# Mix phase: attention bias add moved to GpSimd and the next block's preparation stages spread earlier and more evenly over the expert loop

A Trainium2 kernel in raw Bass, reviewed for correctness before it was run.

## The reference

~~~python
import numpy as np
import jax
import jax.numpy as jnp
def _softmax(x, axis=-1):
    return jax.nn.softmax(x, axis=axis)
def _gelu(x):
    return jax.nn.gelu(x, approximate=True)
def _silu(x):
    return jax.nn.silu(x)
def _sigmoid(x):
    return jax.nn.sigmoid(x)
def _layernorm(x, axis=-1, eps=1e-05):
    m = jnp.mean(x, axis=axis, keepdims=True)
    v = jnp.var(x, axis=axis, keepdims=True)
    return (x - m) / jnp.sqrt(v + eps)
def _scatter_add(tgt, idx, src, axis=0):
    return tgt.at[idx].add(src)
def _segment_sum(src, seg, n):
    return jax.ops.segment_sum(src, seg, n)
kernel_name = 'mk_xattn_ffn_d1_seqx_r8_6ff82c'
def setup_inputs(seed: int=0):
    np.random.seed(seed)
    _w = jnp.asarray
    def _rec_inputs():
        import jax
        import jax.numpy as jnp
        _rk = jax.random.key(seed)
        x = -0.0002928 + 1 * jax.random.normal(jax.random.fold_in(_rk, 1), (16, 256, 128), jnp.float32)
        _lenS = 256 - jax.random.randint(jax.random.fold_in(_rk, 7), (16,), 0, max(1, 256 // 4) + 1, jnp.int32)
        _lenS2 = 1601 - jax.random.randint(jax.random.fold_in(_rk, 8), (16,), 0, max(1, 1601 // 4) + 1, jnp.int32)
        _ctx_1024P = jax.random.normal(jax.random.fold_in(_rk, 11), (16, 16, 128), jnp.float32)
        _ctx_1024c = jax.random.dirichlet(jax.random.fold_in(_rk, 511), 0.3 * jnp.ones((16,), jnp.float32), (16, 1601))
        _ctx_1024t = jnp.einsum('bsk,bkd->bsd', _ctx_1024c, _ctx_1024P)
        _ctx_1024t = _ctx_1024t * jax.lax.rsqrt(jnp.mean(jnp.square(_ctx_1024t)) + 1e-12) * 0.953939
        ctx_1024 = -1.39393e-06 + 0.999914 * (_ctx_1024t + 0.3 * jax.random.normal(jax.random.fold_in(_rk, 611), (16, 1601, 128), jnp.float32))
        return (x, ctx_1024)
    x, ctx_1024 = _rec_inputs()
    def _L0_xattn_setup():
        import jax, jax.numpy as jnp
        import numpy as np
        DIM = 128
        NUM_HEAD = 16
        DIM_HEAD = DIM // NUM_HEAD
        key = jax.random.key(seed)
        ks = jax.random.split(key, 11)
        B, S = (2, 256)
        s = 1.0 / np.sqrt(DIM)
        return {'query': jax.random.normal(ks[0], (B, S, DIM), jnp.float32), 'key': jax.random.normal(ks[1], (B, S, DIM), jnp.float32), 'value': jax.random.normal(ks[2], (B, S, DIM), jnp.float32), 'wq': jax.random.normal(ks[3], (DIM, DIM), jnp.float32) * s, 'bq': jax.random.normal(ks[4], (DIM,), jnp.float32) * s, 'wk': jax.random.normal(ks[5], (DIM, DIM), jnp.float32) * s, 'bk': jax.random.normal(ks[6], (DIM,), jnp.float32) * s, 'wv': jax.random.normal(ks[7], (DIM, DIM), jnp.float32) * s, 'bv': jax.random.normal(ks[8], (DIM,), jnp.float32) * s, 'wo': jax.random.normal(ks[9], (DIM, DIM), jnp.float32) * s, 'bo': jax.random.normal(ks[10], (DIM,), jnp.float32) * s}
    _L0_xattn_all = _L0_xattn_setup()
    _L0_xattn_in = {k: v for k, v in _L0_xattn_all.items() if k in ('wq', 'bq', 'wk', 'bk', 'wv', 'bv', 'wo', 'bo')}
    del _L0_xattn_all
    def _L0_ffn_setup():
        import jax, jax.numpy as jnp
        import numpy as np
        E = 32
        H = 128
        I = 64
        G = 8
        TKG = 4
        TOPK = 8
        NSH = 2
        SCALE = 2.5
        key = jax.random.key(seed)
        ks = jax.random.split(key, 10)
        s = 0.02
        return {'hidden_states': jax.random.normal(ks[0], (2, 128, H), jnp.float32), 'gate_w': jax.random.normal(ks[1], (E, H), jnp.float32) * s, 'gate_bias': jax.random.normal(ks[2], (E,), jnp.float32) * s, 'w_gate': jax.random.normal(ks[3], (E, I, H), jnp.float32) * s, 'w_up': jax.random.normal(ks[4], (E, I, H), jnp.float32) * s, 'w_down': jax.random.normal(ks[5], (E, H, I), jnp.float32) * s, 'sh_gate': jax.random.normal(ks[6], (I * NSH, H), jnp.float32) * s, 'sh_up': jax.random.normal(ks[7], (I * NSH, H), jnp.float32) * s, 'sh_down': jax.random.normal(ks[8], (H, I * NSH), jnp.float32) * s}
    _L0_ffn_all = _L0_ffn_setup()
    _L0_ffn_in = {k: v for k, v in _L0_ffn_all.items() if k in ('gate_w', 'gate_bias', 'w_gate', 'w_up', 'w_down', 'sh_gate', 'sh_up', 'sh_down')}
    del _L0_ffn_all
    return {'x': x, 'ctx_1024': ctx_1024, 'L0_xattn_wq': _L0_xattn_in['wq'], 'L0_xattn_bq': _L0_xattn_in['bq'], 'L0_xattn_wk': _L0_xattn_in['wk'], 'L0_xattn_bk': _L0_xattn_in['bk'], 'L0_xattn_wv': _L0_xattn_in['wv'], 'L0_xattn_bv': _L0_xattn_in['bv'], 'L0_xattn_wo': _L0_xattn_in['wo'], 'L0_xattn_bo': _L0_xattn_in['bo'], 'L0_ffn_gate_w': _L0_ffn_in['gate_w'], 'L0_ffn_gate_bias': _L0_ffn_in['gate_bias'], 'L0_ffn_w_gate': _L0_ffn_in['w_gate'], 'L0_ffn_w_up': _L0_ffn_in['w_up'], 'L0_ffn_w_down': _L0_ffn_in['w_down'], 'L0_ffn_sh_gate': _L0_ffn_in['sh_gate'], 'L0_ffn_sh_up': _L0_ffn_in['sh_up'], 'L0_ffn_sh_down': _L0_ffn_in['sh_down']}
def reference(x, ctx_1024, L0_xattn_wq, L0_xattn_bq, L0_xattn_wk, L0_xattn_bk, L0_xattn_wv, L0_xattn_bv, L0_xattn_wo, L0_xattn_bo, L0_ffn_gate_w, L0_ffn_gate_bias, L0_ffn_w_gate, L0_ffn_w_up, L0_ffn_w_down, L0_ffn_sh_gate, L0_ffn_sh_up, L0_ffn_sh_down):
    import jax
    import jax.numpy as jnp
    def _L0_xattn_ref(query, key, value, wq, bq, wk, bk, wv, bv, wo, bo):
        import jax, jax.numpy as jnp
        import numpy as np
        DIM = 128
        NUM_HEAD = 16
        DIM_HEAD = DIM // NUM_HEAD
        B, S, _ = query.shape
        def proj(x, w, b):
            y = x @ w.T + b
            return y.reshape(B, -1, NUM_HEAD, DIM_HEAD).transpose(0, 2, 1, 3)
        Q = proj(query, wq, bq).astype(jnp.float32)
        K = proj(key, wk, bk).astype(jnp.float32)
        V = proj(value, wv, bv).astype(jnp.float32)
        energy = jnp.einsum('bhqd,bhkd->bhqk', Q, K) / np.sqrt(DIM_HEAD).astype(np.float32)
        attn = jax.nn.softmax(energy, axis=-1)
        out = jnp.einsum('bhqk,bhkd->bhqd', attn, V)
        out = out.transpose(0, 2, 1, 3).reshape(B, S, DIM)
        return out @ wo.T + bo
    def _L0_ffn_ref(hidden_states, gate_w, gate_bias, w_gate, w_up, w_down, sh_gate, sh_up, sh_down):
        import jax, jax.numpy as jnp
        import numpy as np
        E = 32
        H = 128
        I = 64
        G = 8
        TKG = 4
        TOPK = 8
        NSH = 2
        SCALE = 2.5
        B, S, Hd = hidden_states.shape
        h = hidden_states.reshape(-1, Hd)
        logits = h.astype(jnp.float32) @ gate_w.T
        scores = jax.nn.sigmoid(logits)
        sc = scores + gate_bias
        grp = sc.reshape(-1, G, E // G)
        group_scores = jax.lax.top_k(grp, 2)[0].sum(-1)
        gidx = jax.lax.top_k(group_scores, TKG)[1]
        gmask = jnp.sum(jax.nn.one_hot(gidx, G, dtype=sc.dtype), axis=1)
        smask = jnp.repeat(gmask, E // G, axis=1)
        masked = jnp.where(smask > 0, sc, jnp.zeros_like(sc))
        tki = jax.lax.top_k(masked, TOPK)[1]
        tkw = jnp.take_along_axis(scores, tki, axis=1)
        tkw = tkw / (tkw.sum(-1, keepdims=True) + 1e-20)
        tkw = tkw * SCALE
        combine = (jax.nn.one_hot(tki, E, dtype=tkw.dtype) * tkw[..., None]).sum(1)
        g = jax.nn.silu(jnp.einsum('th,eih->tei', h, w_gate))
        u = jnp.einsum('th,eih->tei', h, w_up)
        routed = jnp.einsum('tei,ehi->th', g * u * combine[:, :, None], w_down)
        sg = jax.nn.silu(h @ sh_gate.T)
        shared = sg * (h @ sh_up.T) @ sh_down.T
        return (routed + shared).reshape(B, S, Hd)
    x = x + _L0_xattn_ref(_layernorm(x, axis=-1), ctx_1024, ctx_1024, L0_xattn_wq, L0_xattn_bq, L0_xattn_wk, L0_xattn_bk, L0_xattn_wv, L0_xattn_bv, L0_xattn_wo, L0_xattn_bo)
    x = x + _L0_ffn_ref(_layernorm(x, axis=-1), L0_ffn_gate_w, L0_ffn_gate_bias, L0_ffn_w_gate, L0_ffn_w_up, L0_ffn_w_down, L0_ffn_sh_gate, L0_ffn_sh_up, L0_ffn_sh_down)
    return x
_drawn_inputs = setup_inputs
def setup_inputs(seed=0):
    import zlib
    import numpy as np
    out = dict(_drawn_inputs(seed))
    spreads = {}
    factors = {'L0_xattn_bq': 3.131,
     'L0_xattn_bk': 8.0,
     'L0_ffn_gate_w': 8.0,
     'L0_ffn_gate_bias': 8.0,
     'L0_ffn_w_gate': 8.0,
     'L0_ffn_w_up': 8.0,
     'L0_ffn_w_down': 8.0,
     'L0_ffn_sh_gate': 8.0,
     'L0_ffn_sh_up': 8.0,
     'L0_ffn_sh_down': 8.0}
    for name, (base, spread) in spreads.items():
        noise = np.random.default_rng([zlib.crc32(name.encode()), seed]).standard_normal(out[name].shape)
        drawn = base * np.exp(spread * noise) if base else spread * noise
        out[name] = jnp.asarray(drawn.astype(out[name].dtype))
    for name, factor in factors.items():
        out[name] = (out[name] * factor).astype(out[name].dtype)
    return out
~~~

## The kernel before

This version passed the check below.

Parts that the change does not touch are left out, as marked.

~~~python
from contextlib import ExitStack
import numpy as np
import concourse.bass as bass
from concourse import mybir
F32 = mybir.dt.float32
BF16 = mybir.dt.bfloat16
ALU = mybir.AluOpType
ACT = mybir.ActivationFunctionType
AX = mybir.AxisListType
P = 128
B, SQ, D = 16, 256, 128
SK = 1601
NH, DH = 16, 8
QB = SQ // P
NC = (SK + P - 1) // P
LAST = SK - (NC - 1) * P
PAIRS = NH // 2
NPAIR = B * PAIRS
COPIES_K = (0, 0, 0, 1, 1, 2)
COPIES_Q = (0, 1, 2, 0, 1, 0)
NCOPY = len(COPIES_K)
ROWS = NCOPY * DH
VW = 32
NE, NI, TOPK, TOPG, NG = 32, 64, 8, 4, 8
EPJ = P // NI
UNITS = NE // EPJ
TB = 512
TT = TB // P
NBLK = B * SQ // TB
EPS = 1e-5
SCALE = 2.5
QSCALE = float(1.0 / np.sqrt(np.float32(DH)))
BANK = 512
REPLACED = -3.3e38
UNMATCHED = -3.0e38
SLOTS = 4
CT = P // VW
KEYS_OF = ((0, 401), (401, 400), (801, 400), (1201, 400))
QUARTERS = len(KEYS_OF)
ALL = UNITS + 1
PIECES = B - 1
PIECE = -(-3 * ALL * P // PIECES)
F32R = mybir.dt.float32r
class Steps:
    def __init__(self, eng, sem, base=0):
        self.eng, self.sem, self.base, self.n = eng, sem, base, 0
    def mark(self, ins):
        ins.then_inc(self.sem, 1)
        self.n += 1
    def wait(self):
        self.eng.wait_ge(self.sem, self.base + self.n)
    def wait_apart(self, passed):
        self.wait()
        self.eng.sem_inc(passed, 1)
def project(nc, io, ke, qe, ve, kx, qx, qm):
    with ExitStack() as ctx:
        sb = lambda name, shape, dt=F32: ctx.enter_context(nc.sbuf_tensor(name, shape, dt))
        sem = lambda name: ctx.enter_context(nc.semaphore(name))
# ... lines 59 to 74 left out
        ps = ctx.enter_context(nc.psum_tensor("ps1", [P, 8 * BANK], F32))
# ... lines 76 to 91 left out
        GROUPS = [range(g, min(g + 4, NC)) for g in range(0, NC, 4)]
        NG4 = len(GROUPS)
        CONSTS = 16 * 7
        STORES = 16 * (2 * NCOPY + 1)
        @block.gpsimd
        def _(pool):
            for s in range(2):
                pool.sem_inc(stored[s], 16)
            for s in range(2):
                nc.gpsimd.memset(vs[:, s], 0.0).then_inc(const_ready, 1)
            nc.gpsimd.memset(eps[:], EPS).then_inc(const_ready, 1)
            pool.wait_ge(const_ready, 3)
            for s in range(2):
                for h in range(2):
                    nc.gpsimd.memset(vs[:, s, :, :, 9 * h + 8:9 * h + 9], 1.0).then_inc(const_ready, 1)
            with pool.Fori(0, B // 2) as i:
                for s in range(2):
                    n = 2 * i + s
                    pool.wait_ge(k_middle, n + 1)
                    nc.gpsimd.tensor_tensor(kp[:, s, 2], kr[:, s], kp[:, s, 1], ALU.subtract).then_inc(k_split, 1)
        @block.sync
        def _(sp):
            xs = io["x"].rearrange("b (t p) d -> b p t d", p=P)
            def load_x(n, s):
                sp.dma_start(xin[:, s], xs[bass.ds(n, 1)].rearrange("a p t d -> p (a t) d")).then_inc(x_in[s], 16)
            def load_ctx(n, s):
                sp.dma_start(ctxt[:, s], io["ctxT"][bass.ds(n, 1)].rearrange("a c k -> (a c) k")).then_inc(ctx_in[s], 16)
# ... lines 119 to 213 left out
        def _(dve):
            dve.sem_inc(k_rest, 1)
            dve.sem_inc(v_ready, 2)
            PER = QB + 1
            step = Steps(dve, dve_step)
            def norm_a(n, s, uses):
                step.base, step.n = PER * n, 0
                dve.wait_ge(x_in[s], 16 * (uses + 1))
                for t in range(QB):
                    step.mark(nc.vector.bn_stats(st[:, s, t], xin[:, s, t]))
                step.wait_apart(passed)
                for t in range(QB):
                    last = nc.vector.bn_aggr(mv[:, s, t], st[:, s, t])
                last.then_inc(var_ready, 1)
            def norm_b(n, s):
                dve.wait_ge(std_ready, n + 1)
                step.mark(nc.vector.reciprocal(rr[:, s], rs[:, s]))
                step.wait()
                for t in range(QB):
                    last = nc.vector.tensor_scalar(xn[:, s, t], xin[:, s, t], mv[:, s, t, 0:1], rr[:, s, t:t + 1], ALU.subtract, ALU.mult)
# ... lines 234 to 244 left out
            def batch(i, s, last=False):
# ... lines 246 to 249 left out
                dve.wait_ge(k_high, n + 1)
                nc.vector.scalar_tensor_tensor(kr[:, s], k_ps, bqk[:, 1:2], kp[:, s, 0], ALU.add, ALU.subtract).then_inc(k_rest, 1)
                if not last:
                    norm_a(n + 1, 1 - s, i + s)
# ... lines 254 to 274 left out
def attend(nc, io, ke, qe, ve, kx, qx, qm, att, wh, wl):
    with ExitStack() as ctx:
        sb = lambda name, shape, dt=F32: ctx.enter_context(nc.sbuf_tensor(name, shape, dt))
        sem = lambda name: ctx.enter_context(nc.semaphore(name))
# ... lines 279 to 291 left out
        ps = ctx.enter_context(nc.psum_tensor("ps2", [P, 8 * BANK], F32))
# ... lines 293 to 303 left out
        evacuated, picked, normalised = sem("evacuated"), sem("picked"), sem("normalised")
        inverted, pool_step, passed = sem("inverted"), sem("pool_step2"), sem("passed2")
        block = ctx.enter_context(nc.Block())
        MU = 4 * QUARTERS
        TURN = 7
        USES = NC + 1
        BODY = PAIRS * USES
        LOOPS = B - 1
        EVAC = 1
        WEIGHS = 2 * (NC // 4) + 1
# ... lines 314 to 317 left out
        def ring(x, body):
            return x % 3, x - 3 if x >= 3 else max(y for y in range(body) if y % 3 == x) - body
        @block.gpsimd
        def _(pool):
            nc.gpsimd.memset(w_all[:, 3 * ALL * P:], 0.0).then_inc(const_ready, 1)
            pool.wait_ge(const_in, 32)
            nc.gpsimd.tensor_copy(identb[:], ident[:]).then_inc(const_ready, 1)
            def split(i, t, step):
                n, _, _ = of(i, t)
                a = t % 2
                pool.wait_ge(neg_ready, n + 1)
                pool.sem_inc(passed, 1)
                step.mark(nc.gpsimd.tensor_copy(neg_parts[:, a, :, 0], neg[:, a]))
                step.wait()
                step.mark(nc.gpsimd.tensor_tensor(neg_rest[:, a], neg[:, a], neg_parts[:, a, :, 0], ALU.subtract))
                step.wait_apart(passed)
                step.mark(nc.gpsimd.tensor_copy(neg_parts[:, a, :, 1], neg_rest[:, a]))
                step.wait()
                nc.gpsimd.tensor_tensor(neg_parts[:, a, :, 2], neg_rest[:, a], neg_parts[:, a, :, 1], ALU.subtract).then_inc(neg_split, 1)
            first = Steps(pool, pool_step)
            split(0, 0, first)
            split(0, 1, first)
            PER = 3 * PAIRS + 1
            pool.wait_ge(w_in, 16 * 6)
            pool.wait_ge(const_ready, 3)
            with pool.Fori(0, LOOPS) as i:
                step = Steps(pool, pool_step, 6 + PER * i)
                for t in range(PAIRS):
                    split(i, t + 2, step)
                    if t == 0:
                        at = bass.ds(i * PIECE, PIECE)
                        step.mark(nc.gpsimd.tensor_copy(wh[:, at], w_all[:, at]))
                    if t == 1:
                        step.wait()
                        nc.gpsimd.tensor_tensor(wl[:, at], w_all[:, at], wh[:, at].bitcast(F32), ALU.subtract)
            i = LOOPS
            step = Steps(pool, pool_step, 6 + PER * i)
            for t in range(PAIRS - 2):
                split(i, t + 2, step)
        @block.sync
        def _(sp):
# ... lines 359 to 363 left out
            def load(i, t):
# ... lines 365 to 372 left out
                sp.dma_start(vx[s][:], vep[at].rearrange("a p w -> (a p) w")).then_inc(loaded[s], 16)
            def store_neg(i, t, first=False):
                n, s, uses = of(i, t)
                if first:
                    sp.wait_ge(exped, 3)
                else:
# ... lines 379 to 384 left out
            for k, (name, shared) in enumerate((("w_gateT", "sh_gateT"), ("w_upT", "sh_upT"), ("w_downT", "sh_downT"))):
                sp.dma_start(w_all[:, k * ALL * P:(k * ALL + UNITS) * P], io[name]).then_inc(w_in, 16)
                sp.dma_start(w_all[:, (k * ALL + UNITS) * P:(k + 1) * ALL * P], io[shared]).then_inc(w_in, 16)
            store_neg(0, 0, first=True)
            with sp.Fori(0, LOOPS) as i:
                for t in range(PAIRS):
# ... lines 391 to 398 left out
        def _(pe):
            for s in range(SLOTS):
                pe.sem_inc(pair_done[s], 1)
            pe.wait_ge(const_in, 32)
            pe.wait_ge(const_ready, 3)
            def max_unit(i, t, u, prologue=False):
# ... lines 405 to 407 left out
                if u == 0:
                    pe.wait_ge(loaded[s], 16 * 7 * (uses + 1))
                if not prologue:
                    pe.wait_ge(max_reduced, 2 * MU + MU * PAIRS * i + before + 1)
                elif x >= 3:
                    pe.wait_ge(max_reduced, x - 2)
                a, w = KEYS_OF[u % QUARTERS]
                q = u // QUARTERS
                nc.tensor.matmul(m_ps[bank][:, 0:w], qm[s][:, q * P:(q + 1) * P], kx[s][:, a:a + w],
                                 start=True, stop=True).then_inc(max_scored, 1)
            def turn_neg(i, t, first=False, none=False):
                n, _, _ = of(i, t)
                bank, before = ring(USES * (t - 1) + TURN, BODY) if not first else (0, None)
                if not first:
                    pe.wait_ge(exped, BODY * i + before + 1 + 3)
                if not none:
                    pe.wait_ge(neg_split, n + 1)
                for u in range(4):
# ... lines 426 to 435 left out
            def weigh(i, t, k):
# ... lines 437 to 440 left out
                for j in range(4):
                    c = min(4 * g + j, NC - 1)
                    if h == 0 and (c < NC - 1 or j == 0):
                        pe.wait_ge(exped, BODY * i + USES * t + use(c) + 1 + 3)
                    w, cols = (P, slice(SQ * h, SQ * h + SQ)) if c < NC - 1 else (LAST, slice(j * P, (j + 1) * P))
# ... lines 446 to 449 left out
            def pick_out(i, t, before=False):
                n, _, _ = of(i, t)
                half, ones, h = 1 - t // CT % 2, t % CT // 2, t % 2
                if t % CT == 0 and not before:
                    pe.wait_ge(evacuated, n + 1)
                if t == CT and not before:
                    pe.wait_ge(normalised, i + 1)
                for j in range(CT):
# ... lines 458 to 462 left out
            ORDER = "SMSMSMMSMOSMSWMSMTMSWMSMSWMSMMSWMSMWWW"
            def pair(i, t, turn=True, ahead=True):
                c = u = k = 0
                for what in ORDER:
                    if what == "S":
                        score(i, t, c)
                        c += 1
                    elif what == "M":
                        if ahead:
                            max_unit(i, t + 2, u)
                        u += 1
                    elif what == "W":
                        weigh(i, t, k)
                        k += 1
                    elif what == "O":
                        pick_out(i, t)
                    else:
                        assert c == TURN
                        turn_neg(i, t + 1, none=not turn)
                assert (c, u, k) == (NC, MU, WEIGHS)
            for t in range(2):
                for u in range(MU):
                    max_unit(0, t, u, prologue=True)
            for t in range(CT, PAIRS):
                pick_out(-1, t, before=True)
            turn_neg(0, 0, first=True)
            with pe.Fori(0, LOOPS) as i:
                for t in range(PAIRS):
# ... lines 491 to 497 left out
        def _(act):
            act.wait_ge(const_ready, 3)
            act.sem_inc(exped, 2)
            def copy_neg(i, t, first=False):
                n, _, _ = of(i, t)
                act.wait_ge(scored, 1 if first else USES * (n - 1) + TURN + 2)
                bank, _ = ring(USES * (t - 1) + TURN, BODY) if not first else (0, None)
                nc.scalar.copy(neg_rows[t % 2][:], t_ps[bank]).then_inc(exped, 1)
            def evacuate(i, t):
# ... lines 507 to 513 left out
            def pair(i, t):
                n, s, uses = of(i, t)
                for c in range(NC):
# ... lines 517 to 523 left out
                    nc.scalar.activation(prob[t % 2][0:w, c], s_ps[bank][0:w, :], ACT.Exp).then_inc(exped, 1)
            copy_neg(0, 0, first=True)
            with act.Fori(0, LOOPS) as i:
                for t in range(PAIRS):
# ... lines 528 to 533 left out
        def _(dve):
# ... lines 535 to 558 left out
            def pair(i, t, ahead=True):
                for u in range(MU):
                    if ahead:
                        reduce_unit(i, t + 2, u)
                    if t == CT - 1 and u >= MU // 2 and u % 2 == 0:
                        invert(i, (u - MU // 2) // 2)
                if t == CT - 1:
# ... lines 566 to 581 left out
def mix(nc, io, att, wh, wl, out):
    with ExitStack() as ctx:
        sb = lambda name, shape, dt=F32: ctx.enter_context(nc.sbuf_tensor(name, shape, dt))
        sem = lambda name: ctx.enter_context(nc.semaphore(name))
        ident = sb("ident3", [P, P])
        identb = sb("identb3", [P, P], BF16)
        wo, gw = sb("wo", [P, D]), sb("gw", [P, NE])
        bo, gb = sb("bo", [P, D]), sb("gb", [P, NE])
        eps = sb("eps3", [P, 1])
        part = lambda w, k, j: w[:, (k * ALL + j) * P:(k * ALL + j + 1) * P]
        spread_f = sb("spread_f", [3 * NE, UNITS, P])
        spread = sb("spread", [3 * NE, UNITS, P], BF16)
        x1 = [sb(f"x1{s}", [P, TT, D]) for s in range(2)]
        hf = sb("hf", [P, TB])
        hh = [sb(f"hh{s}", [P, TB], F32R) for s in range(2)]
        hl = [sb(f"hl{s}", [P, TB], F32R) for s in range(2)]
        ct = [sb(f"ct{s}", [3 * NE, TB], BF16) for s in range(2)]
        xin = sb("xin3", [P, TT, D])
        ot = sb("ot", [P, TB])
        st, mv, rs = sb("st3", [P, TT, 6]), sb("mv3", [P, TT, 2]), sb("rs3", [P, TT])
# ... lines 602 to 617 left out
        y = sb("y", [P, TT, D])
        ps = ctx.enter_context(nc.psum_tensor("ps3", [P, 8 * BANK], F32))
        bank = lambda n: ps[:, n * BANK:(n + 1) * BANK]
        g_ps, u_ps, c_ps = [bank(0), bank(1)], [bank(2), bank(3)], [bank(4), bank(5)]
        y_ps = bank(6)
        z_ps = bank(7)
        z_tiles = z_ps.rearrange("p (t d) -> p t d", t=TT)
        z_bf = z_ps.bitcast(BF16)[0:3 * NE, 0:TB]
        const_in, const_ready = sem("const_in3"), sem("const_ready3")
        x_in, ob_ready = sem("x_in3"), sem("ob_ready")
        pe_stage, act_stage, dve_stage = sem("pe_stage"), sem("act_stage"), sem("dve_stage")
        gated, up, spreaded = sem("gated"), sem("up"), sem("spreaded")
        silued, multiplied, weighted = sem("silued"), sem("multiplied"), sem("weighted")
        hi_ready, lo_ready, downed = sem("hi_ready"), sem("lo_ready"), sem("downed")
        y_copied, y_turned = sem("y_copied"), sem("y_turned")
        y_ready, y_stored = sem("y_ready"), sem("y_stored")
        dve_step, passed = sem("dve_step3"), sem("passed3")
        block = ctx.enter_context(nc.Block())
        PE_ST, ACT_ST, DVE_ST = 4, 5, 5
        CONSTS = 6
        STEPS = 44
        def blocks(eng, prepare, expert_block):
            for k in range(ALL):
                prepare(0, 0, k)
            expert_block(0, 0, lambda k: prepare(1, 1, k), first=True)
            with eng.Fori(0, NBLK // 2 - 1) as i:
                for s in (1, 0):
                    n = 2 * i + 2 - s
                    expert_block(n, s, lambda k: prepare(n + 1, 1 - s, k))
            expert_block(NBLK - 1, 1, lambda k: None)
        @block.gpsimd
        def _(pool):
            nc.gpsimd.memset(eps[:], EPS).then_inc(const_ready, 1)
            pool.wait_ge(const_in, 16 * CONSTS)
            nc.gpsimd.tensor_copy(identb[:], ident[:]).then_inc(const_ready, 1)
            nc.gpsimd.tensor_copy(spread[:], spread_f[:]).then_inc(const_ready, 1)
            pool.sem_inc(lo_ready, 2)
            def prepare(n, s, k):
                if k == 0:
                    if type(n) is not int or n > 0:
                        pool.wait_ge(pe_stage, PE_ST * n - PE_ST + 1)
                        pool.sem_inc(passed, 1)
                    nc.gpsimd.tensor_copy(ot[:].rearrange("p (b q) -> p b q", q=SQ),
                                          att[:, bass.ds(1 + n * (TB // SQ), TB // SQ)]).then_inc(ob_ready, 1)
            def low(m, a):
                pool.wait_ge(hi_ready, m + 1)
                nc.gpsimd.tensor_tensor(hid_lo[a][:], hid[a][:], hid_hi[a][:].bitcast(F32), ALU.subtract).then_inc(lo_ready, 1)
            def expert_block(n, s, stage, first=False):
                for j in range(ALL):
                    if j or not first:
                        low(ALL * n + j - 1, (s + j - 1) % 2)
                    stage(j)
            blocks(pool, prepare, expert_block)
            low(ALL * NBLK - 1, (ALL * NBLK - 1) % 2)
        @block.sync
        def _(sp):
            xt = io["x"].rearrange("b (t p) d -> p (b t) d", p=P)
            ot_ = out.rearrange("b (t p) d -> p (b t) d", p=P)
            for t, name in ((ident, "ident"), (wo, "woT"), (gw, "gate_wT"), (spread_f, "spread")):
                sp.dma_start(t[:], io[name]).then_inc(const_in, 16)
            sp.dma_start(bo[:], io["bo"].partition_broadcast(P)).then_inc(const_in, 16)
            sp.dma_start(gb[:], io["gate_bias"].partition_broadcast(P)).then_inc(const_in, 16)
            sp.dma_start(xin[:], xt[:, 0:TT]).then_inc(x_in, 16)
            def store(n):
                sp.wait_ge(y_ready, n + 3)
                sp.dma_start(ot_[:, bass.ds(TT * n, TT)], y[:]).then_inc(y_stored, 16)
            def load(n):
                sp.wait_ge(dve_stage, DVE_ST * (n - 1) + 1)
                sp.dma_start(xin[:], xt[:, bass.ds(TT * n, TT)]).then_inc(x_in, 16)
            load(1)
            load(2)
# ... lines 689 to 691 left out
            for n in range(NBLK - 3, NBLK):
                store(n)
            sp.wait_ge(y_stored, 16 * NBLK + 16)
        @block.tensor
        def _(pe):
            pe.wait_ge(const_in, 16 * CONSTS)
            pe.wait_ge(const_ready, 3)
            pe.sem_inc(downed, 2)
            def prepare(n, s, k):
                if k == 5:
                    pe.wait_ge(ob_ready, n + 1)
                    pe.wait_ge(y_ready, n + 1)
                    for t in range(TT):
                        last = nc.tensor.matmul(z_tiles[:, t], ot[:, t * P:(t + 1) * P], wo[:], start=True, stop=True)
                elif k == 9:
                    pe.wait_ge(dve_stage, DVE_ST * n + 3)
                    for t in range(TT):
                        last = nc.tensor.transpose(z_tiles[:, t], hn[:, t], ident[:])
                elif k == 11:
                    pe.wait_ge(act_stage, ACT_ST * n + 3)
                    for t in range(TT):
                        last = nc.tensor.matmul(z_ps[:, t * NE:(t + 1) * NE], hf[:, t * P:(t + 1) * P], gw[:], start=True, stop=True)
                elif k == 16:
                    pe.wait_ge(dve_stage, DVE_ST * n + 5)
                    for t in range(TT):
                        last = nc.tensor.transpose(z_bf[:, t * P:(t + 1) * P], cp[:, t].rearrange("p c e -> p (c e)"), identb[:])
                else:
                    return
                last.then_inc(pe_stage, 1)
            def product(out, k, j, hi, lo, start, stop):
                for w, x in ((wh, hi), (wl, hi), (wh, lo)):
                    last = nc.tensor.matmul(out, part(w, k, j), x[:], start=start and w is wh and x is hi,
                                            stop=stop and x is lo, skip_group_check=True)
                return last
            def down(n, j, a):
# ... lines 727 to 736 left out
            def expert_block(n, s, stage, first=False):
                for j in range(ALL):
                    a, m = (s + j) % 2, ALL * n + j
                    if j == 0:
                        pe.wait_ge(dve_stage, DVE_ST * n + 5)
                    pe.wait_ge(silued, m + 1)
                    product(g_ps[a], 0, j, hh[s], hl[s], True, True).then_inc(gated, 1)
                    pe.wait_ge(weighted, m + 1)
                    product(u_ps[a], 1, j, hh[s], hl[s], True, True).then_inc(up, 1)
                    if j == 0:
                        pe.wait_ge(act_stage, ACT_ST * (n + 1))
                    if j < UNITS:
                        nc.tensor.matmul(c_ps[a], spread[:, j], ct[s][:], start=True, stop=True).then_inc(spreaded, 1)
                    if j == 3 and not first:
                        turn_y(n - 1)
                    stage(j)
                    if j >= 2:
                        down(n, j - 2, a)
                    elif not first:
                        down(n - 1, ALL + j - 2, a)
            blocks(pe, prepare, expert_block)
            for j in (ALL - 2, ALL - 1):
                down(NBLK - 1, j, (1 + j) % 2)
            turn_y(NBLK - 1)
        @block.scalar
        def _(act):
            act.wait_ge(const_ready, 3)
            def prepare(n, s, k):
                if k == 7:
                    act.wait_ge(dve_stage, DVE_ST * n + 2)
                    ins = nc.scalar.activation(rs[:], mv[:, :, 1], ACT.Sqrt, bias=eps[:])
                elif k == 10:
                    act.wait_ge(pe_stage, PE_ST * n + 2)
                    nc.scalar.copy(hf[:], z_ps).then_inc(act_stage, 1)
                    ins = nc.scalar.copy(hh[s][:], z_ps)
                elif k == 12:
                    act.wait_ge(pe_stage, PE_ST * n + 3)
                    ins = nc.scalar.activation(score[:].rearrange("p t e -> p (t e)"), z_ps[:, 0:TT * NE], ACT.Exp, scale=-1.0)
                elif k == 16:
                    act.wait_ge(pe_stage, PE_ST * n + 4)
                    ins = nc.scalar.copy(ct[s][:], z_bf)
                else:
                    return
                ins.then_inc(act_stage, 1)
            def copy_y(n):
                act.wait_ge(downed, ALL * (n + 1) + 2)
                nc.scalar.copy(yt[:], y_ps).then_inc(y_copied, 1)
            def high(m, a):
                act.wait_ge(weighted, m + 3)
                act.wait_ge(downed, m + 1)
                nc.scalar.copy(hid_hi[a][:], hid[a][:]).then_inc(hi_ready, 1)
            def expert_block(n, s, stage, first=False):
                for j in range(ALL):
                    a, m = (s + j) % 2, ALL * n + j
                    if j == 2 and not first:
                        copy_y(n - 1)
                    act.wait_ge(gated, m + 1)
                    act.wait_ge(weighted, m + 1)
                    nc.scalar.activation(sg[a][:], g_ps[a], ACT.Silu).then_inc(silued, 1)
                    if j or not first:
                        high(m - 1, 1 - a)
                    stage(j)
            act.sem_inc(silued, 2)
            act.sem_inc(y_copied, 1)
            blocks(act, prepare, expert_block)
            high(ALL * NBLK - 1, (ALL * NBLK - 1) % 2)
            copy_y(NBLK - 1)
        @block.vector
        def _(dve):
            dve.wait_ge(const_in, 16 * CONSTS)
            step = Steps(dve, dve_step)
            def prepare(n, s, k):
                    flat = lambda t: t[:].rearrange("p t e -> p (t e)")
                    if k == 6:
                        step.base, step.n = STEPS * n, 0
                        dve.wait_ge(x_in, 16 * (n + 1))
                        dve.wait_ge(pe_stage, PE_ST * n + 1)
                        nc.vector.tensor_tensor(x1[s][:], z_tiles, xin[:], ALU.add).then_inc(dve_stage, 1)
                        dve.wait_ge(dve_stage, DVE_ST * n + 1)
                        step.mark(nc.vector.tensor_tensor(x1[s][:], x1[s][:], bo[:].unsqueeze(1).broadcast_to([P, TT, D]), ALU.add))
                        step.wait()
                        for t in range(TT):
                            step.mark(nc.vector.bn_stats(st[:, t], x1[s][:, t]))
                        step.wait_apart(passed)
                        for t in range(TT):
                            last = nc.vector.bn_aggr(mv[:, t], st[:, t])
                        last.then_inc(dve_stage, 1)
                    elif k == 8:
                        dve.wait_ge(act_stage, ACT_ST * n + 1)
                        step.mark(nc.vector.reciprocal(rs[:], rs[:]))
                        step.wait()
                        for t in range(TT):
                            last = nc.vector.tensor_scalar(hn[:, t], x1[s][:, t], mv[:, t, 0:1], rs[:, t:t + 1], ALU.subtract, ALU.mult)
                        last.then_inc(dve_stage, 1)
                    elif k == 11:
                        dve.wait_ge(act_stage, ACT_ST * n + 3)
                        nc.vector.tensor_tensor(hl[s][:], hf[:], hh[s][:].bitcast(F32), ALU.subtract).then_inc(dve_stage, 1)
                    elif k == 13:
                        dve.wait_ge(act_stage, ACT_ST * n + 4)
                        step.mark(nc.vector.tensor_scalar(score[:], score[:], 1.0, None, ALU.add))
                        step.wait()
                        step.mark(nc.vector.reciprocal(score[:], score[:]))
                        step.wait()
                        step.mark(nc.vector.tensor_tensor(biased[:], score[:], gb[:].unsqueeze(1).broadcast_to([P, TT, NE]), ALU.add))
                        step.wait()
                        four = flat(biased).rearrange("p (g a b) -> p g a b", a=2, b=2)
                        step.mark(nc.vector.tensor_tensor(hi[:], four[:, :, :, 0], four[:, :, :, 1], ALU.max))
                        step.mark(nc.vector.tensor_tensor(lo[:], four[:, :, :, 0], four[:, :, :, 1], ALU.min))
                        step.wait()
                        step.mark(nc.vector.tensor_tensor(top[:], hi[:, :, 0], hi[:, :, 1], ALU.max))
                        step.mark(nc.vector.tensor_tensor(second[:], hi[:, :, 0], hi[:, :, 1], ALU.min))
                        step.mark(nc.vector.tensor_tensor(lo[:, :, 0], lo[:, :, 0], lo[:, :, 1], ALU.max))
                        step.wait()
                        step.mark(nc.vector.tensor_tensor(second[:], second[:], lo[:, :, 0], ALU.max))
                        step.wait()
                        step.mark(nc.vector.tensor_tensor(flat(gscore), top[:], second[:], ALU.add))
                    elif k == 14:
                        step.wait_apart(passed)
                        for t in range(TT):
                            step.mark(nc.vector.max(best[:, t], gscore[:, t]))
                        step.wait()
                        step.mark(nc.vector.memset(best[:, :, TOPG:8], UNMATCHED))
                        step.wait_apart(passed)
                        for t in range(TT):
                            step.mark(nc.vector.match_replace(gleft[:, t], best[:, t], gscore[:, t], REPLACED))
                        step.wait()
                        step.mark(nc.vector.tensor_tensor(gleft[:], gleft[:], gscore[:], ALU.is_lt))
                        step.wait()
                        step.mark(nc.vector.tensor_tensor(flat(masked).rearrange("p (g e) -> p g e", e=NE // NG),
                                                          flat(biased).rearrange("p (g e) -> p g e", e=NE // NG),
                                                          flat(gleft).unsqueeze(2).broadcast_to([P, TT * NG, NE // NG]), ALU.mult))
                        step.wait_apart(passed)
                        for t in range(TT):
                            step.mark(nc.vector.max(best[:, t], masked[:, t]))
                    elif k == 15:
                        step.wait_apart(passed)
                        for t in range(TT):
                            step.mark(nc.vector.match_replace(left[:, t], best[:, t], masked[:, t], REPLACED))
                        step.wait()
                        step.mark(nc.vector.tensor_tensor(left[:], left[:], masked[:], ALU.is_lt))
                        step.wait()
                        step.mark(nc.vector.tensor_tensor(cw[:], score[:], left[:], ALU.mult))
                        step.wait()
                        step.mark(nc.vector.tensor_reduce(total[:], cw[:], AX.X, ALU.add))
                        step.wait()
                        step.mark(nc.vector.tensor_scalar(total[:], total[:], 1e-20, None, ALU.add))
                        step.wait()
                        step.mark(nc.vector.reciprocal(total[:], total[:]))
                        step.wait()
                        step.mark(nc.vector.scalar_tensor_tensor(cw[:], cw[:], SCALE, total[:].unsqueeze(2).broadcast_to([P, TT, NE]), ALU.mult, ALU.mult))
                        step.wait()
                        step.mark(nc.vector.tensor_copy(cp[:, :, 0], cw[:]))
                        step.wait()
                        step.mark(nc.vector.tensor_tensor(cr[:], cw[:], cp[:, :, 0], ALU.subtract))
                        step.wait()
                        step.mark(nc.vector.tensor_copy(cp[:, :, 1], cr[:]))
                        step.wait()
                        nc.vector.tensor_tensor(cp[:, :, 2], cr[:], cp[:, :, 1], ALU.subtract).then_inc(dve_stage, 1)
                        assert step.n == STEPS
            def add_y(n, s):
                dve.wait_ge(y_turned, n + 1)
                dve.wait_ge(y_stored, 16 * n + 16)
                nc.vector.tensor_tensor(y[:], z_tiles, x1[s][:], ALU.add).then_inc(y_ready, 1)
            def expert_block(n, s, stage, first=False):
                for j in range(ALL):
# ... lines 902 to 904 left out
                    if j < UNITS:
                        nc.vector.tensor_tensor(gu[a][:], sg[a][:], u_ps[a], ALU.mult).then_inc(multiplied, 1)
                        dve.wait_ge(lo_ready, m + 1)
                        dve.wait_ge(multiplied, UNITS * n + j + 1)
                        dve.wait_ge(spreaded, UNITS * n + j + 1)
                        nc.vector.tensor_tensor(hid[a][:], gu[a][:], c_ps[a], ALU.mult).then_inc(weighted, 1)
                    else:
                        dve.wait_ge(lo_ready, m + 1)
                        nc.vector.tensor_tensor(hid[a][:], sg[a][:], u_ps[a], ALU.mult).then_inc(weighted, 1)
                    if j == 4 and not first:
                        add_y(n - 1, 1 - s)
                    stage(j)
            dve.sem_inc(weighted, 2)
            dve.sem_inc(y_ready, 2)
            dve.sem_inc(y_stored, 16)
            blocks(dve, prepare, expert_block)
            add_y(NBLK - 1, 1)
INPUTS = {
    "x": (B, SQ, D), "ctxT": (B, D, SK), "wqT": (D, D), "wkT": (D, D), "wvT": (D, D), "woT": (D, D),
    "bq": (D,), "bk": (D,), "bv": (D,), "bo": (D,), "gate_wT": (D, NE), "gate_bias": (NE,),
    "w_gateT": (D, NE * NI), "w_upT": (D, NE * NI), "w_downT": (P, UNITS * D),
    "sh_gateT": (D, P), "sh_upT": (D, P), "sh_downT": (P, D),
    "ident": (P, P), "pick": (P, 2, 4, VW), "spread": (3 * NE, UNITS, P),
}
def build(nc, io, out):
    ke = nc.dram_tensor("k_parts", (B, P, NCOPY, SK), BF16).ap()
    qe = nc.dram_tensor("q_parts", (B, P, NCOPY, SQ), BF16).ap()
    ve = nc.dram_tensor("v_pairs", (B, PAIRS, P, NC * VW), F32).ap()
    with ExitStack() as ctx:
        sb = lambda name, shape, dt=F32: ctx.enter_context(nc.sbuf_tensor(name, shape, dt))
        att = sb("att", [P, B + 1, SQ])
        wh, wl = sb("wh", [P, PIECES * PIECE], F32R), sb("wl", [P, PIECES * PIECE], F32R)
        with ExitStack() as operands:
            slots = lambda name, width: [operands.enter_context(nc.sbuf_tensor(f"{name}{s}", [P, width], BF16)) for s in range(SLOTS)]
# ... lines 939 to 956 left out
def kernel(x, ctx_1024, L0_xattn_wq, L0_xattn_bq, L0_xattn_wk, L0_xattn_bk, L0_xattn_wv, L0_xattn_bv,
# ... lines 958 to 962 left out
    given = {
        "x": host(x), "ctxT": host(ctx_1024).transpose(0, 2, 1),
        "wqT": host(L0_xattn_wq).T, "wkT": host(L0_xattn_wk).T, "wvT": host(L0_xattn_wv).T, "woT": host(L0_xattn_wo).T.reshape(2, CT, 2 * DH, D).transpose(1, 0, 2, 3).reshape(D, D),
        "bq": host(L0_xattn_bq), "bk": host(L0_xattn_bk), "bv": host(L0_xattn_bv), "bo": host(L0_xattn_bo),
        "gate_wT": host(L0_ffn_gate_w).T, "gate_bias": host(L0_ffn_gate_bias),
        "w_gateT": host(L0_ffn_w_gate).reshape(NE * NI, D).T, "w_upT": host(L0_ffn_w_up).reshape(NE * NI, D).T,
# ... lines 969 to 974 left out
    for name, shape in INPUTS.items():
# ... lines 976 to 978 left out
        io[name] = nc.dram_tensor(f"in_{name}", shape, mybir.dt.from_np(a.dtype), kind="ExternalInput").ap()
    out = nc.dram_tensor("out", (B, SQ, D), F32, kind="ExternalOutput").ap()
# ... lines 981 to 984 left out
~~~

## The change

The change shortens the Vector engine's share of preparing the next token block. GpSimd adds `bo` into `xin` ahead of time and signals `x_biased`, so Vector does a single add from PSUM before the layer norm. The preparation stages move to smaller `k`, and the long routing chain is cut into more, shorter pieces between expert units. The previous block's output is turned and added at `j == 2`, and the gate matmul starts as soon as `hf`, its only operand from ScalarE, is ready.

~~~diff
--- before.py
+++ after.py
@@ -623,20 +623,20 @@
         z_ps = bank(7)
         z_tiles = z_ps.rearrange("p (t d) -> p t d", t=TT)
         z_bf = z_ps.bitcast(BF16)[0:3 * NE, 0:TB]
         const_in, const_ready = sem("const_in3"), sem("const_ready3")
-        x_in, ob_ready = sem("x_in3"), sem("ob_ready")
+        x_in, x_biased, ob_ready = sem("x_in3"), sem("x_biased"), sem("ob_ready")
         pe_stage, act_stage, dve_stage = sem("pe_stage"), sem("act_stage"), sem("dve_stage")
         gated, up, spreaded = sem("gated"), sem("up"), sem("spreaded")
         silued, multiplied, weighted = sem("silued"), sem("multiplied"), sem("weighted")
         hi_ready, lo_ready, downed = sem("hi_ready"), sem("lo_ready"), sem("downed")
         y_copied, y_turned = sem("y_copied"), sem("y_turned")
         y_ready, y_stored = sem("y_ready"), sem("y_stored")
-        dve_step, passed = sem("dve_step3"), sem("passed3")
+        dve_step, passed, gathers = sem("dve_step3"), sem("passed3"), sem("gathers")
         block = ctx.enter_context(nc.Block())
         PE_ST, ACT_ST, DVE_ST = 4, 5, 5
         CONSTS = 6
-        STEPS = 44
+        STEPS = 43
         def blocks(eng, prepare, expert_block):
             for k in range(ALL):
                 prepare(0, 0, k)
             expert_block(0, 0, lambda k: prepare(1, 1, k), first=True)
@@ -655,11 +655,14 @@
             def prepare(n, s, k):
                 if k == 0:
                     if type(n) is not int or n > 0:
                         pool.wait_ge(pe_stage, PE_ST * n - PE_ST + 1)
-                        pool.sem_inc(passed, 1)
+                        pool.sem_inc(gathers, 1)
                     nc.gpsimd.tensor_copy(ot[:].rearrange("p (b q) -> p b q", q=SQ),
                                           att[:, bass.ds(1 + n * (TB // SQ), TB // SQ)]).then_inc(ob_ready, 1)
+                elif k == 1:
+                    pool.wait_ge(x_in, 16 * (n + 1))
+                    nc.gpsimd.tensor_tensor(xin[:], xin[:], bo[:].unsqueeze(1).broadcast_to([P, TT, D]), ALU.add).then_inc(x_biased, 1)
             def low(m, a):
                 pool.wait_ge(hi_ready, m + 1)
                 nc.gpsimd.tensor_tensor(hid_lo[a][:], hid[a][:], hid_hi[a][:].bitcast(F32), ALU.subtract).then_inc(lo_ready, 1)
             def expert_block(n, s, stage, first=False):
@@ -697,19 +700,19 @@
             pe.wait_ge(const_in, 16 * CONSTS)
             pe.wait_ge(const_ready, 3)
             pe.sem_inc(downed, 2)
             def prepare(n, s, k):
-                if k == 5:
+                if k == 3:
                     pe.wait_ge(ob_ready, n + 1)
                     pe.wait_ge(y_ready, n + 1)
                     for t in range(TT):
                         last = nc.tensor.matmul(z_tiles[:, t], ot[:, t * P:(t + 1) * P], wo[:], start=True, stop=True)
-                elif k == 9:
+                elif k == 6:
                     pe.wait_ge(dve_stage, DVE_ST * n + 3)
                     for t in range(TT):
                         last = nc.tensor.transpose(z_tiles[:, t], hn[:, t], ident[:])
-                elif k == 11:
-                    pe.wait_ge(act_stage, ACT_ST * n + 3)
+                elif k == 8:
+                    pe.wait_ge(act_stage, ACT_ST * n + 2)
                     for t in range(TT):
                         last = nc.tensor.matmul(z_ps[:, t * NE:(t + 1) * NE], hf[:, t * P:(t + 1) * P], gw[:], start=True, stop=True)
                 elif k == 16:
                     pe.wait_ge(dve_stage, DVE_ST * n + 5)
@@ -746,9 +749,9 @@
                     if j == 0:
                         pe.wait_ge(act_stage, ACT_ST * (n + 1))
                     if j < UNITS:
                         nc.tensor.matmul(c_ps[a], spread[:, j], ct[s][:], start=True, stop=True).then_inc(spreaded, 1)
-                    if j == 3 and not first:
+                    if j == 2 and not first:
                         turn_y(n - 1)
                     stage(j)
                     if j >= 2:
                         down(n, j - 2, a)
@@ -761,16 +764,16 @@
         @block.scalar
         def _(act):
             act.wait_ge(const_ready, 3)
             def prepare(n, s, k):
-                if k == 7:
+                if k == 5:
                     act.wait_ge(dve_stage, DVE_ST * n + 2)
                     ins = nc.scalar.activation(rs[:], mv[:, :, 1], ACT.Sqrt, bias=eps[:])
-                elif k == 10:
+                elif k == 7:
                     act.wait_ge(pe_stage, PE_ST * n + 2)
                     nc.scalar.copy(hf[:], z_ps).then_inc(act_stage, 1)
                     ins = nc.scalar.copy(hh[s][:], z_ps)
-                elif k == 12:
+                elif k == 8:
                     act.wait_ge(pe_stage, PE_ST * n + 3)
                     ins = nc.scalar.activation(score[:].rearrange("p t e -> p (t e)"), z_ps[:, 0:TT * NE], ACT.Exp, scale=-1.0)
                 elif k == 16:
                     act.wait_ge(pe_stage, PE_ST * n + 4)
@@ -806,39 +809,38 @@
             dve.wait_ge(const_in, 16 * CONSTS)
             step = Steps(dve, dve_step)
             def prepare(n, s, k):
                     flat = lambda t: t[:].rearrange("p t e -> p (t e)")
-                    if k == 6:
+                    if k == 3:
                         step.base, step.n = STEPS * n, 0
-                        dve.wait_ge(x_in, 16 * (n + 1))
+                        dve.wait_ge(x_biased, n + 1)
                         dve.wait_ge(pe_stage, PE_ST * n + 1)
                         nc.vector.tensor_tensor(x1[s][:], z_tiles, xin[:], ALU.add).then_inc(dve_stage, 1)
                         dve.wait_ge(dve_stage, DVE_ST * n + 1)
-                        step.mark(nc.vector.tensor_tensor(x1[s][:], x1[s][:], bo[:].unsqueeze(1).broadcast_to([P, TT, D]), ALU.add))
-                        step.wait()
                         for t in range(TT):
                             step.mark(nc.vector.bn_stats(st[:, t], x1[s][:, t]))
                         step.wait_apart(passed)
                         for t in range(TT):
                             last = nc.vector.bn_aggr(mv[:, t], st[:, t])
                         last.then_inc(dve_stage, 1)
-                    elif k == 8:
+                    elif k == 5:
                         dve.wait_ge(act_stage, ACT_ST * n + 1)
                         step.mark(nc.vector.reciprocal(rs[:], rs[:]))
                         step.wait()
                         for t in range(TT):
                             last = nc.vector.tensor_scalar(hn[:, t], x1[s][:, t], mv[:, t, 0:1], rs[:, t:t + 1], ALU.subtract, ALU.mult)
                         last.then_inc(dve_stage, 1)
-                    elif k == 11:
+                    elif k == 8:
                         dve.wait_ge(act_stage, ACT_ST * n + 3)
                         nc.vector.tensor_tensor(hl[s][:], hf[:], hh[s][:].bitcast(F32), ALU.subtract).then_inc(dve_stage, 1)
-                    elif k == 13:
+                    elif k == 9:
                         dve.wait_ge(act_stage, ACT_ST * n + 4)
                         step.mark(nc.vector.tensor_scalar(score[:], score[:], 1.0, None, ALU.add))
                         step.wait()
                         step.mark(nc.vector.reciprocal(score[:], score[:]))
                         step.wait()
                         step.mark(nc.vector.tensor_tensor(biased[:], score[:], gb[:].unsqueeze(1).broadcast_to([P, TT, NE]), ALU.add))
+                    elif k == 10:
                         step.wait()
                         four = flat(biased).rearrange("p (g a b) -> p g a b", a=2, b=2)
                         step.mark(nc.vector.tensor_tensor(hi[:], four[:, :, :, 0], four[:, :, :, 1], ALU.max))
                         step.mark(nc.vector.tensor_tensor(lo[:], four[:, :, :, 0], four[:, :, :, 1], ALU.min))
@@ -849,17 +851,18 @@
                         step.wait()
                         step.mark(nc.vector.tensor_tensor(second[:], second[:], lo[:, :, 0], ALU.max))
                         step.wait()
                         step.mark(nc.vector.tensor_tensor(flat(gscore), top[:], second[:], ALU.add))
-                    elif k == 14:
+                    elif k == 11:
                         step.wait_apart(passed)
                         for t in range(TT):
                             step.mark(nc.vector.max(best[:, t], gscore[:, t]))
                         step.wait()
                         step.mark(nc.vector.memset(best[:, :, TOPG:8], UNMATCHED))
                         step.wait_apart(passed)
                         for t in range(TT):
                             step.mark(nc.vector.match_replace(gleft[:, t], best[:, t], gscore[:, t], REPLACED))
+                    elif k == 12:
                         step.wait()
                         step.mark(nc.vector.tensor_tensor(gleft[:], gleft[:], gscore[:], ALU.is_lt))
                         step.wait()
                         step.mark(nc.vector.tensor_tensor(flat(masked).rearrange("p (g e) -> p g e", e=NE // NG),
@@ -867,16 +870,17 @@
                                                           flat(gleft).unsqueeze(2).broadcast_to([P, TT * NG, NE // NG]), ALU.mult))
                         step.wait_apart(passed)
                         for t in range(TT):
                             step.mark(nc.vector.max(best[:, t], masked[:, t]))
-                    elif k == 15:
+                    elif k == 13:
                         step.wait_apart(passed)
                         for t in range(TT):
                             step.mark(nc.vector.match_replace(left[:, t], best[:, t], masked[:, t], REPLACED))
                         step.wait()
                         step.mark(nc.vector.tensor_tensor(left[:], left[:], masked[:], ALU.is_lt))
                         step.wait()
                         step.mark(nc.vector.tensor_tensor(cw[:], score[:], left[:], ALU.mult))
+                    elif k == 14:
                         step.wait()
                         step.mark(nc.vector.tensor_reduce(total[:], cw[:], AX.X, ALU.add))
                         step.wait()
                         step.mark(nc.vector.tensor_scalar(total[:], total[:], 1e-20, None, ALU.add))
@@ -910,9 +914,9 @@
                         nc.vector.tensor_tensor(hid[a][:], gu[a][:], c_ps[a], ALU.mult).then_inc(weighted, 1)
                     else:
                         dve.wait_ge(lo_ready, m + 1)
                         nc.vector.tensor_tensor(hid[a][:], sg[a][:], u_ps[a], ALU.mult).then_inc(weighted, 1)
-                    if j == 4 and not first:
+                    if j == 2 and not first:
                         add_y(n - 1, 1 - s)
                     stage(j)
             dve.sem_inc(weighted, 2)
             dve.sem_inc(y_ready, 2)
~~~

## The check

The check is the build for the chip, then a run in the instruction-level simulator with its race detector on. The run must end, and the outputs must be finite and agree with the reference within bounds. The ways it can end:

A. it passes
B. a data race: two accesses to the same memory (SBUF, PSUM or DRAM) that nothing orders, a PSUM bank conflict among them
C. a semaphore race: a wait that different increments can meet, or an increment or clear that is not ordered with a wait and can change what the wait sees
D. deadlock or hang: instructions wait on each other for ever, whether the build finds the cycle, the simulator stops, or the run times out
E. NaN or inf turns up in an output or on the way
F. wrong values: finite, but they differ from the reference by more than the check allows
G. a read of memory that was never written or still holds another tile's data, or an access out of bounds
H. the build refuses the kernel: no space, an operand or instruction that the hardware rules do not allow, or a check of the builder such as low-precision accumulation
I. the chip stops the program with an error

## The review, before the run

**Gate matmul against the `hh` copy (bank 7): least trusted.** At `k == 7` ScalarE runs two reads of the whole of `z_ps`: `nc.scalar.copy(hf[:], z_ps).then_inc(act_stage, 1)` and then `ins = nc.scalar.copy(hh[s][:], z_ps)`. Per block, `act_stage` reaches 5n+1 after the Sqrt, 5n+2 after `hf`, 5n+3 after `hh`, 5n+4 after the Exp and 5n+5 after `ct`.

TensorE at `k == 8` now waits `pe.wait_ge(act_stage, ACT_ST * n + 2)`, where it used to wait for +3. It then writes `z_ps[:, t * NE:(t + 1) * NE]` for four t, which is columns 0 to 127 of the same bank on all 128 partitions. The operand `hf` is indeed complete at +2. The destination is not free, because the `hh` copy is still reading those columns.

Other edges were tried as a replacement:
- At j = 8, PE's `silued, m+1` with the initial 2 proves only the Silu of unit 6.
- `weighted, m+1` likewise proves only unit 6.
- ScalarE issues the `hh` copy after the Silu of unit 7 and `high` of unit 6, so neither wait covers it.
- `down(n, 6, a)` comes after `stage(8)`.
- In the prologue, `prepare(0, 0, 8)` has only the wait for 2.

A 512-column ScalarE read of PSUM takes (172+512)/1.2, about 570 ns. The first matmul is released when that read begins, so the two overlap in time and not merely on paper. The Trainium skill's PSUM page says a TensorE write and a ScalarE read on one bank and quadrant collide. If the copy read logits in place of activations, `hl = hf - hh` would mask part of the damage numerically, but the access stays unordered.

**`xin`.** GpSimd waits `x_in` for 16(n+1), adds in place and signals `x_biased`. Vector waits n+1, reads, and raises `dve_stage` to 5n+1. SP waits for exactly that before `load(n+1)`. This is ordered. `bo` is covered by GpSimd's wait on `const_in`.

**`x1[s]`.** `add_y(n - 1, 1 - s)` at j = 2 reads the buffer that `k == 3` overwrites. PE's k = 3 projection waits for `y_ready` at n+2 in loop terms, which is that `add_y`. Vector then waits for `pe_stage`. This is ordered.

**Other `z_ps` uses.** `turn_y` at j = 2 follows PE's j = 0 wait for `act_stage` 5(n+1), so the `ct` copy is done. The k = 3 projection follows `add_y`'s read. The k = 6 transposes wait for `dve_stage` +3, past the x1 add. The k = 16 transposes wait for +5, which follows the Exp through Vector's k = 9 wait. All are safe.

**Deadlock.** `copy_y(n-1)` heads ScalarE's j = 2 and needs only PE's downs at j = 0 and 1, so `turn_y` at j = 2 can complete. `add_y` follows, and then PE's k = 3. GpSimd's k = 1 needs a load released by the previous block's k = 3 and an earlier store. Stages 5, 6, 7, 8 and 9 each wait on something issued at the same or an earlier j. No cycle was found.

**Counts.** Vector's marks are 4 + 1 + 3 + 7 + 9 + 6 + 6 + 7 = 43, which matches `STEPS = 43`. `pe_stage` still gains 4 per block, and `act_stage` and `dve_stage` still gain 5. `gathers` is never waited on.

**`ot`, `hf`, `hh`, `ct`.** Reuse of `ot` still waits for the previous projection. `hh`, `hl` and `ct` stay double buffered. `hf` is rewritten only after the chain through `dve_stage` +3 and `pe_stage` +2.

**Shapes and numerics.** The broadcast of `bo` is the view Vector used before, now on an SBUF-only GpSimd add. Adding the bias before the projection changes only fp32 rounding.

A 3%, B 91%, C 1%, D 2%, E 0.5%, F 1.5%, G 0.3%, H 0.5%, I 0.2%

Forecast: B

## The result

The version failed with a data race.

~~~text
PsumBankConflict: PSUM bank conflict (core 0): PE WRITE(ps3) and the earlier Activation READ(ps3) both use PSUM bank 7, partitions 0-31, and nothing orders them: the earlier instruction is Activation instruction #2038 and engine PE is only synchronized with Activation instructions through #2037. Two engines may not access one 2048-byte PSUM bank within the same 32-partition quadrant at the same time, reads included and whether or not their bytes overlap (here partitions 0-127 on Activation and 0-127 on PE): the bank is one single-ported RAM per partition and the hardware does not arbitrate. On trn2 the NEFF runs to completion and NRT reports TRAINIUM_NC_ERROR_TYPE_PSUM_COLLISION (NRT_EXEC_COMPLETED_WITH_ERR, code 1004), a colliding read can return corrupted data and a colliding Activation or DVE write is mostly dropped; measured for every pairing of a PE write, an Activation read or write and a DVE read or write in one block, clean across quadrants and across banks. Order the two with a semaphore wait, or put them on different banks. (neuron-cc's scheduler fences such pairs, in a pass concourse does not run; Tile serializes the accesses to each PSUM bank.)
Prior Instruction I-6894 : ACT TensorCopy out=[dt.float32r@hh0_set:[[512, 128], [1, 512]]] in=[dt.float32@ps3_set+3584:[[4096, 128], [1, 512]]]  update:S[act_stage]++1
Current Instruction I-5782 :  PE Matmult wait:S[act_stage]>=2 out=[dt.float32@ps3_set+3584:[[4096, 128], [1, 32]]] in=[dt.float32@gw_set:[[32, 128], [1, 32]], dt.float32@hf_set:[[512, 128], [1, 128]]] start_tensor_calc=True stop_tensor_calc=True tile_size=(128, 128) tile_position=(0, 0) 
~~~

## The repair

A later version passed the same check. Against the failing version:

~~~diff
--- before.py
+++ after.py
@@ -705,19 +705,19 @@
                     pe.wait_ge(ob_ready, n + 1)
                     pe.wait_ge(y_ready, n + 1)
                     for t in range(TT):
                         last = nc.tensor.matmul(z_tiles[:, t], ot[:, t * P:(t + 1) * P], wo[:], start=True, stop=True)
                 elif k == 6:
                     pe.wait_ge(dve_stage, DVE_ST * n + 3)
                     for t in range(TT):
                         last = nc.tensor.transpose(z_tiles[:, t], hn[:, t], ident[:])
                 elif k == 8:
-                    pe.wait_ge(act_stage, ACT_ST * n + 2)
+                    pe.wait_ge(act_stage, ACT_ST * n + 3)
                     for t in range(TT):
                         last = nc.tensor.matmul(z_ps[:, t * NE:(t + 1) * NE], hf[:, t * P:(t + 1) * P], gw[:], start=True, stop=True)
                 elif k == 16:
                     pe.wait_ge(dve_stage, DVE_ST * n + 5)
                     for t in range(TT):
                         last = nc.tensor.transpose(z_bf[:, t * P:(t + 1) * P], cp[:, t].rearrange("p c e -> p (c e)"), identb[:])
                 else:
                     return
                 last.then_inc(pe_stage, 1)
~~~

## Why

**The fault.** One line of the change removed an ordering on PSUM bank 7. At `k == 8` TensorE now waits `pe.wait_ge(act_stage, ACT_ST * n + 2)`. The version before waited for `ACT_ST * n + 3` ahead of the same matmuls.

ScalarE's preparation raises `act_stage` five times per block. Its `k == 7` branch reads the whole of `z_ps` twice:

- `nc.scalar.copy(hf[:], z_ps).then_inc(act_stage, 1)`
- `ins = nc.scalar.copy(hh[s][:], z_ps)`, incremented by the common `ins.then_inc(act_stage, 1)`

For n = 0 the Sqrt makes the count 1, the `hf` copy 2 and the `hh` copy 3. A wait for 2 therefore proves that `hf` is written. It says nothing of the `hh` copy, which comes next on ScalarE and still reads bank 7.

TensorE then runs `nc.tensor.matmul(z_ps[:, t * NE:(t + 1) * NE], hf[:, t * P:(t + 1) * P], gw[:], start=True, stop=True)`. That writes columns 0 to 127 of the same bank for t = 0 to 3. The operand was ready, but nothing made the matmul wait for the second read of its destination: a write after a read with no edge.

**The message.** The tool's operands place the pair:

- `wait:S[act_stage]>=2` is `ACT_ST * n + 2` with n = 0, and `hh0_set` is s = 0. This is the prologue's `prepare(0, 0, 8)`.
- Offset 3584 is 7 × 512, the start of bank 7. The matmul writes 32 columns from there, so it is t = 0.
- PE is "only synchronized with Activation instructions through #2037", while the reader is #2038. By code order, #2037 is the `hf` copy.

The message names partitions 0-31, but both accesses span 0-127, so every quadrant is shared.

**The repair.** It is one line: `ACT_ST * n + 3` is back. In the code shown only ScalarE raises `act_stage`, in program order, and the third increment is attached to the `hh` copy itself. The matmul therefore starts after that read has completed. This cures the overlap. The cost is that the gate matmul waits for one more ScalarE copy, as it did in the passing version before.

The repair diff has no other hunk, and that version passed the check. The moved `k` values, `x_biased`, `gathers`, `STEPS = 43`, and `turn_y` and `add_y` at `j == 2` thus have nothing to do with the failure. Vector's `k == 8` branch already waited for +3 and is also uninvolved.

**Not settled.** The tool stopped at the first pair. By the code the same gap exists for every later block, since TensorE's waits at j = 8 on `silued` and `weighted` reach only unit 6, and ScalarE issues the `hh` copy during unit 7. That was not run. No run shows what values the racing version would have produced, or how long the two accesses overlap.

## On a chip

By the Trainium skill's PSUM page, a TensorE write and a ScalarE read in one bank and quadrant at the same time are not arbitrated: the run ends with status 1004 and the read can return wrong data. The code lets the matmuls start as soon as the `hf` copy completes, just when the next copy reads the bank, so harm is likely whenever the two overlap; no chip run is shown.

## The review in hindsight

The review was right in both letter and place. The deciding step was to split the old wait into two jobs: "The operand `hf` is indeed complete at +2", followed by "The destination is not free, because the `hh` copy is still reading those columns." Numbering the five increments of `act_stage` per block made the gap visible.

It then tried the other edges (`silued`, `weighted`, `down`) as a replacement and noted that `prepare(0, 0, 8)` "has only the wait for 2". That is exactly the instance the tool reported.

One statement is firmer than its support. That "the two overlap in time and not merely on paper" rests on a cycle formula and leaves out the time PE needs to react to the semaphore. The forecast did not need it, because the checker's message rests on ordering alone.

The passing repair bears out what the review cleared: the `xin` handover, the moved stages, the step count and the absence of a cycle.

## What to carry to other kernels

A wait often guards both the operand an instruction reads and the buffer it overwrites. When a change lowers the awaited count because the operand is ready sooner, list every earlier reader and writer of the destination and check that the new count, or another wait, still covers each of them. In PSUM, do this per bank and 32-partition quadrant, because on trn2 simultaneous accesses by two engines to one bank and quadrant collide even when their columns are disjoint.
